# A change to a kernel

A Trainium2 kernel in raw Bass. Each change is traced through the code before it is run; then its result is given, and at the end why.

## The inputs

From the reference program:

~~~python
kernel_name = 'mk_prb_d2_jaxref_r8_79cd21'
~~~

The reference program's inputs, by name, type and shape:

~~~text
L0_attn_hidden_states: float32 [4, 1024, 128]
L0_attn_Wq: float32 [128, 1024]
L0_attn_bq: float32 [1024]
L0_attn_Wk: float32 [128, 1024]
L0_attn_bk: float32 [1024]
L0_attn_Wv: float32 [128, 1024]
L0_attn_bv: float32 [1024]
L0_attn_Wb: float32 [128, 16]
L0_attn_bb: float32 [16]
L0_attn_Wfd: float32 [128, 16]
L0_attn_bfd: float32 [16]
L0_attn_fast_decay_bias: float32 [16]
L0_attn_Wsd: float32 [128, 16]
L0_attn_bsd: float32 [16]
L0_attn_slow_decay_bias: float32 [16]
L0_attn_Wfg: float32 [128, 16]
L0_attn_bfg: float32 [16]
L0_attn_Wsg: float32 [128, 16]
L0_attn_bsg: float32 [16]
L0_attn_Wg: float32 [128, 1024]
L0_attn_bg: float32 [1024]
L0_attn_onorm_w: float32 [64]
L0_attn_Wo: float32 [1024, 128]
L0_attn_bo: float32 [128]
L0_attn_resonance_flux: float32 []
L0_ffn_w_gate: float32 [352, 128]
L0_ffn_w_up: float32 [352, 128]
L0_ffn_w_down: float32 [128, 352]
L1_attn_y: float32 [2, 256, 128]
L1_attn_Wq: float32 [128, 128]
L1_attn_Wk: float32 [128, 128]
L1_attn_Wv: float32 [128, 128]
L1_attn_Wp: float32 [128, 128]
L1_attn_bp: float32 [128]
L1_ffn_Wg: float32 [128, 8]
L1_ffn_bg: float32 [8]
L1_ffn_W1: float32 [8, 128, 512]
L1_ffn_b1: float32 [8, 512]
L1_ffn_W2: float32 [8, 512, 128]
L1_ffn_b2: float32 [8, 128]
~~~

## The kernel

This version passes the check below. Parts that the changes do not touch are left out, as marked.

~~~python
from contextlib import ExitStack
import concourse.bass as bass
import numpy as np
from concourse import mybir
F32 = mybir.dt.float32
BF16 = mybir.dt.bfloat16
ALU = mybir.AluOpType
ACT = mybir.ActivationFunctionType
AX = mybir.AxisListType.X
ds = bass.ds
P = 128
D = 128
B, L = 4, 1024
T = B * L // P
H0, DK = 16, 64
HD = H0 * DK
INNER = 352
BLOCK = 16
H1, D1 = 16, 8
E1, HID = 8, 512
NT = T + E1 - 1
WROW = HID + HID + HID // P + D
LN_EPS = 1e-5
TB = L // P
STEPS = 4
MASKED = -1e30
BOUND = 0.99 * DK
SUB = 16
NB = P // SUB
LEVELS = 3
I32 = mybir.dt.int32
EXPONENT = 0x7F800000
ROUNDER = 1.5 * 2 ** 22
TIES_DOWN = 1.0 - 2.0 ** -22
class Count:
    def __init__(self, eng, sem, per=0):
        self.eng, self.sem, self.per, self.base, self.n = eng, sem, per, 0, 0
    def start(self, i):
        self.base, self.n = i * self.per, 0
    def done(self, ins):
        self.n += 1
        ins.then_inc(self.sem, 1)
    def link(self, ins):
        self.done(ins)
        self.eng.wait_ge(self.sem, self.base + self.n)
    def end(self):
        assert self.n == self.per, (self.n, self.per)
def layer_kernel(nc, a, out):
    ctx = ExitStack()
    with ctx:
        def sem(name):
            return ctx.enter_context(nc.semaphore(name))
        def sb(name, shape, dt=F32, scope=ctx):
            return scope.enter_context(nc.sbuf_tensor(name, shape, dt))
        def dram(name, shape):
            return nc.dram_tensor(name, shape, F32, kind="Internal").ap()
        proj_s = dram("proj_s", (B * L, 4 * HD))
# ... lines 58 to 64 stand in the diff
        l_s = dram("l_s", (H0, NB, T, 2, SUB))
        cf_s = dram("cf_s", (2, 4, H0 // 2, NB, T, SUB))
        pc_s = dram("pc_s", (2, T, H0 // 2, 4))
        res_s = dram("res_s", (P, T * D))
        xs_s = dram("xs_s", (NT * P, D))
        ys_s = dram("ys_s", (NT * P, D))
        bias_s = nc.dram_tensor("bias_s", (3, 4 * HD), BF16, kind="Internal").ap()
        qk_s = nc.dram_tensor("qk_s", (2, 3, P, B * L), BF16, kind="Internal").ap()
        banks = ctx.enter_context(nc.psum_tensor("banks", [P, 8 * 512], F32))
        bank = [banks[:, 512 * n:512 * n + 512] for n in range(8)]
        res = sb("res", [P, T, D])
        ident = sb("ident", [P, P])
        ones_row = sb("ones_row", [1, P])
        stats = sb("stats", [P, 4, T])
        rf_c = sb("rf_c", [P, 1])
        capped_flag = sb("capped_flag", [1, 1], mybir.dt.int32)
        rf_abs = sb("rf_abs", [P, 1])
        one_rf = sb("one_rf", [P, 1])
        bmask = sb("bmask", [P, NB])
        halves = sb("halves", [P, LEVELS, 2])
        half4 = sb("half4", [P, 2, 4])
        bnx = sb("bnx", [P, B, 2])
        bmin = sb("bmin", [P, 1])
        sU = ExitStack()
        gu = sb("gu", [P, 4, T, SUB], scope=sU)
        sA = ExitStack()
        xnT = sb("xnT", [P, B * L], scope=sA)
        s1 = ExitStack()
        fc = sb("fc", [P, T * D], scope=s1)
        xn = sb("xn", [P, T, D], scope=s1)
        xq = sb("xq", [P, T, D], scope=s1)
        fa = sb("fa", [P, T * D], scope=s1)
        above_fa = sb("above_fa", [P, T * D], scope=s1)
        fsc = sb("fsc", [P, 2, T * D // BLOCK], scope=s1)
        NW = 6 * P + INNER
        wraw = sb("wraw", [P, NW], scope=s1)
        wqt = sb("wqt", [P, NW], scope=s1)
        wguT = sb("wguT", [P, 2, 3 * P], scope=s1)
        wdT = sb("wdT", [P, 3, P], scope=s1)
        xqT = sb("xqT", [P, 2, P], scope=s1)
        silu_g = sb("silu_g", [P, 2, INNER], scope=s1)
        hid = sb("hid", [P, 2, INNER], scope=s1)
        hq = sb("hq", [P, 2, INNER], scope=s1)
        hqT = sb("hqT", [P, 2, 3, P], scope=s1)
        fc_top = fc[:, T * D - NW:T * D]
        sW = ExitStack()
        wproj = sb("wproj", [P, 4 * HD], scope=sW)
        gates = sb("gates", [5 * H0, B * L], scope=sW)
        ones3 = sb("ones3", [P, P], BF16, scope=sW)
        wgate = sb("wgate", [P, 5 * H0], scope=sW)
        bgate = sb("bgate", [5 * H0, 3], scope=sW)
        beta_row = sb("beta_row", [P, 2 * H0], scope=sW)
        sb_tok = sb("sb_tok", [P, T, H0], scope=sW)
        bias_p = sb("bias_p", [P, 4 * HD // P], scope=sW)
        bias_r = sb("bias_r", [P, 2, 4 * HD // P], scope=sW)
        bias_h = sb("bias_h", [P, 3, 4 * HD // P], BF16, scope=sW)
        sW.close()
        s1.close()
        s2 = ExitStack()
        bias3 = sb("bias3", [P, 4 * HD], BF16, scope=s2)
        prj_sq = sb("prj_sq", [P, 3, HD], scope=s2)
        prj = sb("prj", [P, 4, 4 * HD], scope=s2)
        prj_n = sb("prj_n", [P, 2, 2, 2 * H0], scope=s2)
        prj_f = sb("prj_f", [P, T, 3 * H0], scope=s2)
        prj_eps = sb("prj_eps", [P, 1], scope=s2)
        vv = sb("vv", [P, T, H0], scope=s2)
        s2.close()
        sA.close()
        SPARE = 3792
# ... lines 134 to 137 left out
        rb = sb("rb", [P, 2 * NB, T, SUB], scope=sG)
        pb = sb("pb", [P, T, 4], scope=sG)
        pball = sb("pball", [P, NB * T * 4], scope=sG)
        cend = sb("cend", [P, 2, T, SUB], scope=sG)
        gam = sb("gam", [P, 2, T, SUB], scope=sG)
        pq = sb("pq", [P, NB, T, 4], scope=sG)
# ... lines 144 to 148 left out
        ssa = sb("ssa", [P, 2, H0, 2 * SUB], scope=sG)
# ... lines 150 to 366 left out
        nblk_out = [sem(f"nblk_out{n}") for n in range(2)]
# ... lines 368 to 373 left out
        nb_in = sem("nb_in")
# ... lines 375 to 434 left out
        again = [gu_in, p_std, ka_turned, kt_kept, ss_mm, ss_kept, pb_set, pb_out, pball_in, gate_set, gate_out, cc_set, nb_in, inv_set, inv_out, pc_in, zero_set, lm_set, kq_turned, kq_kept, sq_set, nrm_mm, nrm_set, nrm_out, cf_kept, cv_set, kq_mm, g_mm2, half_set, st_set, g_kept, y_mm, ny_set, am_mm, a_kept, kc_set, z_mm] + x_mm + x_set + u_mm
# ... lines 436 to 455 left out
            dve.tensor_scalar(mean, tot, 1.0 / D, LN_EPS, ALU.mult, ALU.add).then_inc(var_done, 1)
            dve.wait_ge(std_done, layer + 1)
            c.link(dve.reciprocal(rstd, tot))
            c.link(dve.tensor_tensor(dst[:, :, :], dst[:, :, :], rstd.unsqueeze(2).to_broadcast([P, T, D]), ALU.mult))
        FP = T // 2
        gate2, up2 = (banks[:, 512 * n:512 * n + 1024].rearrange("p (y w) -> p y w", y=2)[:, :, 0:INNER] for n in (1, 3))
        down2 = banks[:, 512 * 6:512 * 8].rearrange("p (y w) -> p y w", y=2)[:, :, 0:D]
        turn2 = banks[:, 512 * 6:512 * 8].rearrange("p (y w) -> p y w", y=2)[:, :, P:4 * P]
        STEPS1 = B * H1 // 2
        A_UNITS = [(t, c) for t in range(TB) for c in ((1, 0) if t >= 4 else (0,))]
        B_UNITS = [(j, c) for j in range(TB) for c in ((0, 1) if j < 4 else (1,))]
        UNITS, LAG = len(A_UNITS), 3
        def schedule(s):
            for k in range(UNITS):
                if k == 2:
                    yield "m", s - 1, 0
                if k == 3:
                    yield "t", s - 3, 0
                yield "a", s, k
                if k < LAG:
                    yield "b", s - 2, UNITS - LAG + k
                else:
                    yield "b", s - 1, k - LAG
                if k >= UNITS - TB:
                    yield "v", s - 2, k - (UNITS - TB)
        program = [x for s in range(STEPS1 + 3) for x in schedule(s) if 0 <= x[1] < STEPS1]
        ring = [x for x in program if x[0] in "amb"]
        place = {x: n for n, x in enumerate(ring)}
        def slot(x):
            return place[x] % 3
        def slot_of(x):
            return banks[:, 1024 * slot(x):1024 * slot(x) + 1024].rearrange("p (e w) -> p e w", e=2)
        def wait_slot(eng, x):
            if place[x] >= 3:
                kind, s, k = ring[place[x] - 3]
                if kind == "a":
                    eng.wait_ge(a_read, UNITS * s + k + 1)
                elif kind == "m":
                    eng.wait_ge(m_read, s + 1)
                else:
                    eng.wait_ge(b_read, UNITS * s + k + 1)
        def a_width(k):
            t, c = A_UNITS[k]
            return min(512, (t + 1) * P - 512 * c)
        def b_span(k):
            j, c = B_UNITS[k]
            return max(P * j, 512 * c), 512 * c + 512
        def prob_at(j):
            return sum(TB - x for x in range(j)) * P
        def round_blocks(dve, c, src, n, y, step, sc):
            def blocks(x):
                return x.rearrange("p (n k) -> p n k", k=BLOCK)
            scale, inv = sc[:, 0, 0:n], sc[:, 1, 0:n]
            c.link(dve.tensor_reduce(scale, blocks(src), AX, ALU.max, apply_absolute_value=True))
            c.link(dve.tensor_scalar(scale, scale, 1.0 / 6.0, 1e-12, ALU.mult, ALU.max))
            c.link(dve.reciprocal(inv, scale))
            c.link(dve.scalar_tensor_tensor(out=blocks(y), in0=blocks(src), scalar=TIES_DOWN, in1=inv.unsqueeze(2).to_broadcast([P, n, BLOCK]), op0=ALU.mult, op1=ALU.mult))
            c.link(dve.tensor_scalar(step.bitcast(I32), y.bitcast(I32), EXPONENT, None, ALU.bitwise_and))
            c.link(dve.tensor_scalar(step, step, 1.0, ROUNDER, ALU.max, ALU.mult))
            c.link(dve.tensor_tensor(y, y, step, ALU.add))
            return dve.tensor_tensor(y, y, step, ALU.subtract)
        def scaled(eng, y, n, sc, dst):
            def blocks(x):
                return x.rearrange("p (n k) -> p n k", k=BLOCK)
            return eng.tensor_tensor(blocks(dst), blocks(y), sc[:, 0, 0:n].unsqueeze(2).to_broadcast([P, n, BLOCK]), ALU.mult)
        PAIR = 2 * INNER
        NPB = PAIR // BLOCK
        def pair_of(buf, p):
            return buf[:, PAIR * (p % 2):PAIR * (p % 2) + PAIR]
        def scales_of(p):
            return fsc[:, :, NPB * (p % 2):NPB * (p % 2) + NPB]
        PT = T // 8
        inv_mem = res[:, :, :].rearrange("p t d -> p (t d)")
        nb = inv_mem[:, 0:PT * SUB * SUB].rearrange("p (t n) -> p t n", t=PT)
        tb = inv_mem[:, PT * SUB * SUB:2 * PT * SUB * SUB].rearrange("p (t n) -> p t n", t=PT)
        tt = inv_mem[:, 2 * PT * SUB * SUB:3 * PT * SUB * SUB].rearrange("p (t n) -> p t n", t=PT)
        iprod = inv_mem[:, 3 * PT * SUB * SUB:3 * PT * SUB * SUB + PT * (SUB - 1) * (SUB - 1)]
        PART_AT = (2, 2, 1, 1, 1, 1, 1, 1)
        INVERSE = ((1, 2, 3), (4, 5, 6), (7, 8), (9,), (10,), (11,), (12,), (13,), (14,), (15,))
        GROUPS = 4 * T
        MASKS, ZERO_AT = 9, 22
        TILE_IN = 16 * (6 + 5 * NB)
        def first(k):
            return k // 4 % TB == 0
        def later(k):
            return sum(not first(j) for j in range(k + 1))
        def heads(k):
            g = k % 4
            return [(m, 4 * g + m, slice(64 * (m % 2), 64 * (m % 2) + 64), m // 2) for m in range(4)]
        def inverse_of(k, lv):
            if lv == 0:
                return xc0[:, k // 4 % 2, 4 * (k % 4):4 * (k % 4) + 4, :]
            return (xc1, xc2, tw)[lv - 1][:, k % 2, :, :]
        def slot4(k):
            return bank[4 * (k % 2):4 * (k % 2) + 4]
        HALVES = (slice(0, 64), slice(64, 128))
        ssm0 = ssm[:, 0, 0, :]
        xs0 = ssm[:, 0, 1:3, :].rearrange("p y (e n) -> p y e n", e=2)
        def products0(k, half_):
            return slot4(k)[3 - half_][:, 0:64]
        def updates0(k):
            return slot4(k)[3][:, 64:128]
        def quarters(lv):
            return [(0, HALVES[0], HALVES[1])] if lv == LEVELS - 1 else [(b, HALVES[b], HALVES[b]) for b in range(2)]
        def products(k, lv, b):
            at = (0, 256)[lv - 1]
            return slot4(k)[b][:, at:at + 4 * (SUB << lv)]
        def updates(k, lv, b):
            at = (128, 0)[lv - 1]
            return slot4(k)[b][:, at:at + 4 * (SUB << lv)]
        def span4(k, first_bank, banks_):
            at = 512 * (4 * (k % 2) + first_bank)
            return banks[:, at:at + 512 * banks_]
        def chunk_sync(sp):
            pj = proj_s.rearrange("(t p) n -> t p n", p=P)
            def load_part(c):
# ... lines 572 to 580 stand in the diff
                    sp.dma_start(blk_s[PT * c:PT * c + PT, kind, :, :, :, :].rearrange("t h j s o -> (h j) t (s o)"), src).then_inc(inv_out, 16)
            ms = mem_s.rearrange("(t p) n -> t p n", p=P)
            def load_tokens(i):
                n = i % 2
                sp.dma_start(qkv_t[:, n, :], pj[i, :, 0:3 * HD]).then_inc(tile_in[n], 16)
            def load_left(i):
                n = i % 2
                for m in range(2):
                    for j in range(NB):
                        sp.dma_start(lt_[32 * m + 2 * j:32 * m + 2 * j + 2, n, :, SUB * j:SUB * j + SUB], l_s[8 * m:8 * m + 8, j, i, :, :].rearrange("g k o -> k g o")).then_inc(tile_in[n], 16)
            def load_blocks(i):
                n = i % 2
                sp.dma_start(xc0[:, n, :, :], blk_s[i, 0, :, :, :, :].rearrange("h j s o -> (j s) h o")).then_inc(tile_in[n], 16)
                for m in range(4):
                    for b in range(2):
                        at = 32 * m + SUB * b
                        for half_ in range(2):
                            sp.dma_start(xt0[at:at + SUB, n, :, half_, 32 * b + SUB:32 * b + 2 * SUB], blk_s[i, 1, m:H0:4, 4 * half_ + 2 * b + 1, :, :].rearrange("g s o -> s g o"))\
                                .then_inc(tile_in[n], 16)
                for j in range(NB):
                    sp.dma_start(blk[SUB * j:SUB * j + SUB, n, :, SUB * j:SUB * j + SUB], blk_s[i, 2, :, j, :, :].rearrange("h s o -> s h o")).then_inc(tile_in[n], 16)
            def load_right(i):
                n = i % 2
                for m in range(2):
                    sp.dma_start(rt_[32 * m:32 * m + 16, n, :, :].rearrange("r g (j s) -> r (g j) s", s=SUB),
                                 r_s[8 * m:8 * m + 8, :, :, i, :].rearrange("g j r s -> r (g j) s")).then_inc(tile_in[n], 16)
            def load_ends(i):
                n = i % 2
                for e in range(2):
                    sp.dma_start(cft[e:64:2, n, :].rearrange("p (j o) -> p j o", o=SUB), cf_s[e, :, :, :, i, :].rearrange("k g j o -> (k g) j o")).then_inc(tile_in[n], 16)
            for e in range(2):
                for k, src in enumerate((gates_s[H0 + e:2 * H0:2, :], gates_s[2 * H0 + e:3 * H0:2, :], vnorm_s[e:H0:2, :])):
                    for b in range(B):
                        sp.dma_start(bd[64 * e:64 * e + 64, k, b, :], src[:, b * L:b * L + L].rearrange("h (c o) -> h c o", c=TB)).then_inc(bd_in, 16)
            for i in range(2):
                load_tokens(i)
            load_part(0)
            sp.wait_ge(pb_set, 1)
            sp.dma_start(pb_s.rearrange("h j n -> (h j) n"), pb[:, :, :].rearrange("p t q -> p (t q)")).then_inc(pb_out, 16)
            sp.wait_ge(pb_out, 16)
            for h in range(H0):
                sp.dma_start(pball[NB * h:NB * h + NB, :], pb_s[h, :, :].rearrange("j n -> (j n)").partition_broadcast(NB))\
                    .then_inc(pball_in, 16)
            sp.dma_start(blk_s[:, 2, :, :, :, :].rearrange("t h j s o -> (h j) t (s o)"),
                         gl[:, :, 2:2 + SUB, :].rearrange("p t s o -> p t (s o)")).then_inc(gate_out, 16)
            sp.dma_start(l_s.rearrange("h j t k o -> (h j) t (k o)"), gl[:, :, 0:2, :].rearrange("p t k o -> p t (k o)")).then_inc(gate_out, 16)
            store_part(0)
            sp.wait_ge(gate_out, 32)
            sp.wait_ge(lm_set, MASKS)
            for i in range(2):
                load_left(i)
            sp.wait_ge(gate_set, 1)
            sp.dma_start(r_s[:, :, 0:NB, :, :].rearrange("h j r t s -> (h j) (r t s)"), rb[:, 0:NB, :, :].rearrange("p r t s -> p (r t s)")).then_inc(gate_out, 16)
            sp.wait_ge(inv_out, 32)
            sp.wait_ge(zero_set, 3)
            for i in range(2):
                load_blocks(i)
            sp.wait_ge(gate_set, 2)
            sp.dma_start(r_s[:, :, NB:2 * NB, :, :].rearrange("h j r t s -> (h j) (r t s)"), rb[:, NB:2 * NB, :, :].rearrange("p r t s -> p (r t s)")).then_inc(gate_out, 16)
            sp.wait_ge(gate_out, 64)
            for i in range(2):
                load_right(i)
            sp.wait_ge(gate_set, 3)
            for e in range(2):
                for k, src in enumerate((gam[:, 0], gam[:, 1], cend[:, 0], cend[:, 1])):
                    sp.dma_start(cf_s[e, k].rearrange("g j t o -> (g j) (t o)"), src[64 * e:64 * e + 64].rearrange("p t o -> p (t o)")).then_inc(gate_out, 16)
            for e in range(2):
                sp.dma_start(pc_s[e].rearrange("t g q -> g t q"), pq[64 * e:64 * e + 64:NB, NB - 1, :, :]).then_inc(gate_out, 16)
            sp.wait_ge(gate_out, 16 * 14)
            for i in range(2):
                load_ends(i)
            for e in range(2):
                sp.dma_start(pcb[64 * e:64 * e + 64, :], pc_s[e, :, :, :].rearrange("t h q -> (t h q)").partition_broadcast(64)).then_inc(pc_in, 16)
            end_phase(sp)
            load_part(1)
            def store_tile(i):
                sp.wait_ge(o_set, 4 * i + 4)
                sp.dma_start(ms[i, :, :], o_sb[:, i % 2, :]).then_inc(o_kept, 16)
            for i in range(2, T):
                c = i // PT
                if i % PT == 0:
                    store_part(c)
                store_tile(i - 2)
                sp.wait_ge(av_mm, 4 * i - 4)
                sp.wait_ge(s_new, 4 * i - 4)
                load_tokens(i)
                load_right(i)
                load_left(i)
                if i % PT == 0:
                    sp.wait_ge(inv_out, 32 * (c + 1))
                load_blocks(i)
                load_ends(i)
                if i % PT == 0 and c + 1 < T // PT:
                    load_part(c + 1)
            sp.dma_start(res[:, :, :].rearrange("p t d -> p (t d)"), res_s).then_inc(res_in, 16)
            store_tile(T - 2)
            sp.wait_ge(av_mm, GROUPS - 4)
            sp.wait_ge(kc_set, GROUPS - 4)
            sp.wait_ge(cv_set, GROUPS - 4)
            sp.dma_start(wout, a["Wo"].rearrange("(c p) d -> p c d", p=P)).then_inc(ld4, 16)
            sp.dma_start(bout, a["bo"].partition_broadcast(P)).then_inc(ld4, 16)
            for e in range(2):
                sp.dma_start(onw[DK * e:DK * e + DK, :], a["onorm_w"].rearrange("(d a) -> d a", a=1)).then_inc(ld4, 16)
            store_tile(T - 1)
            sp.wait_ge(o_kept, 16 * T)
            end_phase(sp)
        def chunk_pool(pool):
            for x in ffn_sems + ln_sems + bias_sems:
                pool.sem_clear(x)
            pool.memset(half[:, :], 0.0).then_inc(lm_set, 1)
            pool.memset(umask[:, :], 1.0).then_inc(lm_set, 1)
            pool.wait_ge(lm_set, 2)
            pool.memset(half[0:64, 0:1], 1.0).then_inc(lm_set, 1)
            pool.wait_ge(lm_set, 3)
            pool.memset(half[64:128, 1:2], 1.0).then_inc(lm_set, 1)
            pool.wait_ge(lm_set, 4)
            pool.affine_select(out=umask[:, :], in_=umask[:, :], compare_op=ALU.is_ge, fill=0.0, base=0,
                               pattern=[[1, P]], channel_multiplier=-1).then_inc(lm_set, 1)
            for n in range(2):
                pool.memset(lt_[:, n, :, :], 0.0).then_inc(lm_set, 1)
            pool.memset(ssm[:, :, :, :], 0.0).then_inc(lm_set, 1)
            pool.memset(sqr[:, :, :, :, :], 0.0).then_inc(lm_set, 1)
# ... lines 703 to 709 stand in the diff
                if i in (ZERO_AT + 2, ZERO_AT + 4):
                    y = (i - ZERO_AT) // 2 - 1
                    pool.memset((blk[:, :, :, :].rearrange("p n h t -> p (n h t)"), xt0[:, :, :, :, :].rearrange("p n g q t -> p (n g q t)"))[y], 0.0).then_inc(zero_set, 1)
            for n in range(2):
                pool.wait_ge(nblk_out[n], 16 * (T // 2))
            end_phase(pool)
            pool.memset(S_t[:, :, :], 0.0).then_inc(zero_set, 1)
            pool.memset(ttw[:, :, :, :], 0.0).then_inc(zero_set, 1)
            bs = Count(pool, bx_set)
            bs.link(pool.memset(bx[:, 0, :, :, :], 0.0))
            for j in range(2):
                bs.link(pool.memset(bx[:, 0, j, j, :], 1.0))
            def bound_step(t):
                if t == 0:
                    pool.wait_ge(bd_in, 16 * 6 * B)
                old, new = bx[:, t, :, :, :], bx[:, t + 1, :, :, :]
                bs.link(pool.tensor_tensor(bt[:, :, :, :], old, bd[:, 0:2, :, t].unsqueeze(2).to_broadcast([P, 2, 3, B]), ALU.mult))
                bs.link(pool.tensor_tensor(bt[:, :, 2, :], bt[:, :, 2, :], bd[:, 2, :, t].unsqueeze(1).to_broadcast([P, 2, B]), ALU.add))
                for j in range(2):
                    bs.link(pool.tensor_scalar(new[:, j], bt[:, 1 - j], rf_abs[:, 0:1], None, ALU.mult))
                bs.link(pool.tensor_tensor(new, new, bt[:, :, :, :], ALU.add))
            def lower_half(k, lv):
                y, w = k % 2, SUB << lv
                if lv == 0:
                    pool.wait_ge(tile_in[k // 4 % 2], TILE_IN * (k // 8 + 1))
                else:
                    pool.wait_ge(tw_set[lv - 1], k + 1)
                    pool.wait_ge(half_set, 3 * k + lv)
                if k >= 2:
                    if lv + 1 < LEVELS:
                        pool.wait_ge(tw_set[lv + 1], k - 1)
                    else:
                        pool.wait_ge(am_mm, k - 1)
                if lv == LEVELS - 1:
                    pool.tensor_copy(tw[0:64, k % 2, :, 0:w], xc2[0:64, k % 2, :, :])
                pool.tensor_scalar(inverse_of(k, lv + 1)[:, :, w:2 * w], inverse_of(k, lv), halves[:, lv, 1:2], None, ALU.mult).then_inc(half_set, 1)
            def gate_scores(k):
                pool.wait_ge(a_kept, k + 1)
                pool.wait_ge(g_kept, k + 1)
                if k >= 1:
                    pool.wait_ge(av_mm, k)
                pool.tensor_tensor(ag[:, :, :], ah[:, k % 2, :, 0:P], gt_sb[:, k % 2, :, :], ALU.mult).then_inc(ag_set, 1)
            def scale_values(k):
                i, g = k // 4, k % 4
                pool.wait_ge(cf_kept, i + 1)
                if k >= 2:
                    pool.wait_ge(z_mm, k - 1)
                pool.tensor_tensor(nycv[:, k % 2, :, P:2 * P].rearrange("p h (m v) -> p h m v", m=2),
                                  cf[:, i % 2, 32:64].rearrange("p (m h) -> p h m", m=2)[:, 4 * g:4 * g + 4, :].unsqueeze(3).to_broadcast([P, 4, 2, DK]),
                                  qkv_t[:, i % 2, 2 * HD + 256 * g:2 * HD + 256 * g + 256].rearrange("p (h v) -> p h v", v=DK).unsqueeze(2).to_broadcast([P, 4, 2, DK]),
                                  ALU.mult).then_inc(cv_set, 1)
            def square_state(k):
                g = k % 4
                if first(k):
                    return
                st = S_t[:, 2 * g:2 * g + 2, :].rearrange("p h v -> p (h v)")
                pool.wait_ge(s_new, k - 3)
                if later(k - 1):
                    pool.wait_ge(sq_set, later(k - 1))
                pool.tensor_tensor(sqs[:, :], st, st, ALU.mult).then_inc(sqs_set, 1)
            def copy_keys(k):
                i, g = k // 4, k % 4
                pool.wait_ge(tile_in[i % 2], TILE_IN * (i // 2 + 1))
                if k >= 2:
                    pool.wait_ge(am_mm, k - 1)
                pool.tensor_copy(stk[:, k % 2, :, P:P + DK], qkv_t[:, i % 2, HD + 256 * g:HD + 256 * g + 256].rearrange("p (h v) -> p h v", v=DK)).then_inc(kc_set, 1)
            for k in range(GROUPS + 1):
                if k < GROUPS:
                    lower_half(k, 0)
# ... lines 779 to 790 left out
        def chunk_pe(pe):
# ... lines 792 to 839 left out
            def factors(k):
# ... lines 841 to 845 left out
                for m, h, r, p in heads(k):
                    rows = slice(32 * (m % 2), 32 * (m % 2) + 16)
                    last = pe.matmul(cols(bk[2 + m % 2], p), rt_[rows, n, h // 2, :], lt_[rows, n, h // 2, :], start=True, stop=True)
                last.then_inc(g_mm2, 1)
            def lower(k, lv):
# ... lines 851 to 859 left out
                if lv == 0:
                    for half_, rows in enumerate(HALVES):
                        last = pe.matmul(products0(k, half_), ssm0[rows, :], inverse_of(k, 0)[rows, :, :].rearrange("p h c -> p (h c)"), start=True, stop=True)
                for m, h, r, p in heads(k) if lv else ():
                    for out_, rows, right in quarters(lv):
                        last = pe.matmul(products(k, lv, out_)[right, w * m:w * m + w], ssm[rows, lv, m, right], inverse_of(k, lv)[rows, m, :], start=True, stop=True)
                last.then_inc(x_mm[lv], 1)
            def update(k, lv):
# ... lines 868 to 871 left out
                else:
                    for half_, rows in enumerate(HALVES):
                        last = pe.matmul(updates0(k)[rows, :], xt0[:, k // 4 % 2, k % 4, half_, :], xs0[:, k % 2, 1 - half_, :], start=True, stop=True)
                for m, h, r, p in heads(k) if lv else ():
                    turned = ttw[:, k % 2, m, :]
                    for out_, rows, right in quarters(lv):
# ... lines 878 to 961 left out
        def chunk_act(act):
# ... lines 963 to 973 left out
            def keep_key_blocks(i):
                n = i % 2
                if i >= 2:
                    act.wait_ge(nblk_out[n], 16 * (i // 2))
                for y in range(2):
                    act.wait_ge(ss_mm, 2 * i + y + 1)
                    for q in range(4):
                        rows = slice(32 * q, 32 * q + 32)
                        act.copy(ssa[rows, n, 8 * y:8 * y + 8, :].rearrange("p (h e) t -> p e h t", e=2),
                                 banks[rows, 1024 + 1024 * y:2048 + 1024 * y].rearrange("p (e h t) -> p e h t", e=2, t=P)[:, :, :, rows]).then_inc(ss_kept, 1)
# ... lines 984 to 998 left out
            def mask_keys(k, lv):
# ... lines 1000 to 1004 left out
                for q in range(P // (2 * w)):
                    rows, right = slice(2 * w * q, 2 * w * q + w), slice(2 * w * q + w, 2 * w * q + 2 * w)
                    if lv == 0:
                        dst = ssm0[rows, :].rearrange("p (k e b r) -> p e k b r", k=2, e=2, b=2)[:, :, :, q % 2, :]
                    else:
                        dst = ssm[rows, lv, :, right].rearrange("p (k e) t -> p e k t", e=2)
                    last = act.copy(dst, both[rows, :, :, right])
                last.then_inc(masked[lv], 1)
            def keep_lower(k, lv):
                act.wait_ge(x_mm[lv], k + 1)
                if lv:
                    act.wait_ge(u_mm[lv - 1], k + 1)
                elif k >= 2:
                    act.wait_ge(u_mm[LEVELS - 1], k - 1)
                if lv == 0:
                    for m in range(4):
                        rows, own = slice(32 * m, 32 * m + 32), slice(SUB * m, SUB * m + SUB)
                        last = act.copy(xs0[rows, k % 2, :, own], span4(k, 2, 2).rearrange("p (e c) -> p e c", e=2)[rows, :, own])
                for out_, rows, right in quarters(lv) if lv else ():
                    last = act.copy(xs[right, k % 2, 0:4 * (SUB << lv)], products(k, lv, out_)[right, :])
                last.then_inc(x_set[lv], 1)
            def keep_factors(k):
                if k % 4 == 0:
                    i = k // 4
                    act.wait_ge(g_mm2, k + 1)
                    if i >= 2:
                        act.wait_ge(o_set, 4 * i - 4)
                    act.copy(cf[:, i % 2, :], slot4(k)[2][:, 256:320]).then_inc(cf_kept, 1)
            def keep_states(k):
                act.wait_ge(y_mm, k + 1)
                if k >= 2:
                    act.wait_ge(z_mm, k - 1)
                    act.wait_ge(qs_mm, k - 1)
                act.mul(nycv[:, k % 2, :, 0:P].rearrange("p (k e) t -> p e k t", e=2),
                        span4(k, 2, 2).rearrange("p (e c) -> p e c", e=2)[:, :, 0:256].rearrange("p e (k t) -> p e k t", t=P), -1.0).then_inc(ny_set, 1)
            def keep_solved(k):
                act.wait_ge(am_mm, k + 1)
                if k >= 2:
                    act.wait_ge(z_mm, k - 1)
                    act.wait_ge(ag_set, k - 1)
                    act.wait_ge(qs_mm, k - 1)
                act.copy(ah[:, k % 2, :, :].rearrange("p (q e) t -> p q (e t)", e=2),
                         span4(k, 0, 2).rearrange("p (q c) -> p q c", q=2)[:, :, 0:2 * (P + DK)]).then_inc(a_kept, 1)
            act.wait_ge(lm_set, MASKS)
            keep_turned(0)
            keep_factors(0)
            for k in range(GROUPS + 1):
                new, old, more = k < GROUPS, k >= 1, k + 1 < GROUPS
                if old:
                    keep_solved(k - 1)
                if new:
                    for lv in range(LEVELS):
                        mask_keys(k, lv)
                    keep_lower(k, 0)
                    keep_lower(k, 1)
                    keep_states(k)
                    keep_lower(k, 2)
                if more:
                    keep_turned(k + 1)
                    keep_factors(k + 1)
            act.wait_ge(nrm_mm, 1)
            act.activation(bnx[:, :, :].rearrange("p b j -> p (b j)"), bank[0][:, 0:2 * B], ACT.Sqrt).then_inc(bn_root, 1)
            end_phase(act)
        def chunk_dve(dve, seq):
            dve.wait_ge(gu_in, 16 * 4 * H0)
            seq.link(dve.memset(cc[:, 0, :, :, 0:2], 0.0))
            seq.link(dve.memset(cc[:, 0, 0, :, 0:1], 1.0))
            seq.link(dve.memset(cc[:, 0, 1, :, 1:2], 1.0))
            for t in range(SUB):
                w = 2 + t
                src, dst = cc[:, t % 2], cc[:, (t + 1) % 2]
                fd_, sd_ = (gu[:, k, :, t].unsqueeze(2).to_broadcast([P, T, w]) for k in range(2))
                fg_, sg_ = (gu[:, k, :, t].unsqueeze(2).to_broadcast([P, T, w + 1]) for k in (2, 3))
                seq.link(dve.tensor_tensor(ca[:, 0, :, 0:w], src[:, 0, :, 0:w], fd_, ALU.mult))
                seq.link(dve.tensor_tensor(ca[:, 1, :, 0:w], src[:, 1, :, 0:w], sd_, ALU.mult))
                seq.link(dve.scalar_tensor_tensor(out=dst[:, 0, :, 0:w], in0=ca[:, 1, :, 0:w], scalar=rf_c[:, 0:1], in1=ca[:, 0, :, 0:w], op0=ALU.mult, op1=ALU.add))
                seq.link(dve.scalar_tensor_tensor(out=dst[:, 1, :, 0:w], in0=ca[:, 0, :, 0:w], scalar=rf_c[:, 0:1], in1=ca[:, 1, :, 0:w], op0=ALU.mult, op1=ALU.add))
                seq.link(dve.tensor_copy(dst[:, :, :, w], one_rf[:, 0:1].unsqueeze(2).to_broadcast([P, 2, T])))
                seq.link(dve.tensor_tensor(ca[:, 0, :, 0:w + 1], dst[:, 0, :, 0:w + 1], fg_, ALU.mult))
# ... lines 1084 to 1090 stand in the diff
                seq.link(dve.memset(tb[:, :, 0:SUB * SUB:SUB + 1], 1.0))
            def inverse_row(c, s_):
                rows, lower_ = tb.rearrange("p t (s o) -> p t s o", o=SUB), nb.rearrange("p t (s o) -> p t s o", o=SUB)
                sh = [P, PT, s_, s_]
                pr = iprod[:, 0:PT * s_ * s_].rearrange("p (t k j) -> p t k j", k=s_, j=s_)
                seq.link(dve.tensor_tensor(pr, lower_[:, :, s_, 0:s_].unsqueeze(2).to_broadcast(sh), rows[:, :, 0:s_, 0:s_].rearrange("p t j k -> p t k j"), ALU.mult))
                if s_ < SUB - 1:
                    seq.link(dve.tensor_reduce(rows[:, :, s_, 0:s_], pr, AX, ALU.add, negate=True))
                else:
                    dve.tensor_reduce(rows[:, :, s_, 0:s_], pr, AX, ALU.add, negate=True).then_inc(inv_set, 1)
            def end_inverse(c):
                dve.wait_ge(inv_set, 2 * c + 1)
                dve.tensor_copy(tt.rearrange("p t (s o) -> p t s o", o=SUB), tb.rearrange("p t (s o) -> p t o s", o=SUB)).then_inc(inv_set, 1)
            def invert(c):
                begin_inverse(c)
                for s_ in range(1, SUB):
                    inverse_row(c, s_)
                end_inverse(c)
            last = cc[:, SUB % 2]
            for m in range(2):
                seq.link(dve.tensor_copy(pb[:, :, 2 * m:2 * m + 2], last[:, m, :, 0:2]))
            dve.tensor_copy(glc[:, :, :, :], gl[:, :, 0:2, :]).then_inc(pb_set, 1)
            dve.wait_ge(pb_set, 1)
            invert(0)
            dve.wait_ge(pball_in, 16 * H0)
            pv = pball[:, :].rearrange("p (j t q) -> p j t q", j=NB, q=4)
            wide = [P, T, SUB]
            seq.link(dve.memset(rb[:, 0:2, :, :], 0.0))
            for j in range(NB):
                for m in range(2):
                    out_ = rb[:, 2 * (j + 1) + m, :, :] if j < NB - 1 else cend[:, m]
                    r_ = last[:, m, :, 2:2 + SUB]
                    if j == 0:
                        seq.link(dve.tensor_scalar(out_, r_, bmask[:, 0:1], None, ALU.mult))
                        continue
                    prev = [rb[:, 2 * j + k, :, :] for k in range(2)]
                    seq.link(dve.tensor_tensor(ca[:, 0, :, 0:SUB], prev[0], pv[:, j, :, 2 * m].unsqueeze(2).to_broadcast(wide), ALU.mult))
                    seq.link(dve.tensor_tensor(ca[:, 1, :, 0:SUB], prev[1], pv[:, j, :, 2 * m + 1].unsqueeze(2).to_broadcast(wide), ALU.mult))
                    seq.link(dve.tensor_tensor(ca[:, 0, :, 0:SUB], ca[:, 0, :, 0:SUB], ca[:, 1, :, 0:SUB], ALU.add))
                    seq.link(dve.scalar_tensor_tensor(out=out_, in0=r_, scalar=bmask[:, j:j + 1], in1=ca[:, 0, :, 0:SUB], op0=ALU.mult, op1=ALU.add))
                if j == NB // 2 - 2:
                    dve.tensor_copy(pq[:, 0, :, :], pv[:, 0, :, :]).then_inc(gate_set, 1)
            dve.tensor_copy(one_rf[:, :], one_rf[:, :]).then_inc(gate_set, 1)
            dve.wait_ge(gate_set, 1)
            q4 = [P, T, 2, 2]
            for j in range(1, NB):
                v = pq[:, j - 1, :, :].rearrange("p t (i k) -> p t i k", k=2)
                pj_ = pv[:, j, :, :].rearrange("p t (i k) -> p t i k", k=2)
                for k in range(2):
                    seq.link(dve.tensor_tensor(y4[:, k], pj_[:, :, :, k:k + 1].to_broadcast(q4), v[:, :, k:k + 1, :].to_broadcast(q4), ALU.mult))
                seq.link(dve.tensor_tensor(pq[:, j, :, :], y4[:, 0].rearrange("p t i k -> p t (i k)"), y4[:, 1].rearrange("p t i k -> p t (i k)"), ALU.add))
            own = ca[:, :, :, :].rearrange("p m t c -> p (m t c)")[:, 0:(NB - 1) * 4 * T].rearrange("p (j n) -> p j n", j=NB - 1)
            flat = yp[:, :, :].rearrange("p t q -> p (t q)")
            seq.link(dve.tensor_tensor(own, pq[:, 0:NB - 1, :, :].rearrange("p j t q -> p j (t q)"), bmask[:, 1:NB].unsqueeze(2).to_broadcast([P, NB - 1, 4 * T]), ALU.mult))
            seq.link(dve.tensor_reduce(flat, own.rearrange("p j n -> p n j"), AX, ALU.add))
            seq.link(dve.tensor_scalar(yp[:, :, 0:4:3], yp[:, :, 0:4:3], bmask[:, 0:1], None, ALU.add))
            for m in range(2):
                seq.link(dve.tensor_tensor(ca[:, 0, :, 0:SUB], glc[:, :, 0, :], yp[:, :, m].unsqueeze(2).to_broadcast(wide), ALU.mult))
                seq.link(dve.tensor_tensor(ca[:, 1, :, 0:SUB], glc[:, :, 1, :], yp[:, :, 2 + m].unsqueeze(2).to_broadcast(wide), ALU.mult))
                seq.link(dve.tensor_tensor(gam[:, m], ca[:, 0, :, 0:SUB], ca[:, 1, :, 0:SUB], ALU.add))
            dve.tensor_copy(one_rf[:, :], one_rf[:, :]).then_inc(gate_set, 1)
            end_phase(dve)
            dve.wait_ge(lm_set, MASKS)
            dve.wait_ge(zero_set, 5)
            ch = Count(dve, v_tile)
            def keep_scores(k):
                dve.wait_ge(kq_mm, k + 1)
                dve.wait_ge(masked[LEVELS - 1], k + 1)
                if k >= 2:
                    dve.wait_ge(am_mm, k - 1)
                dve.tensor_tensor(stk[:, k % 2, :, 0:P].rearrange("p (k e) t -> p e k t", e=2),
                                  span4(k, 0, 2).rearrange("p (e k w t) -> p e k w t", e=2, w=2, t=P)[:, :, :, 1, :],
                                  umask[:, :].unsqueeze(1).unsqueeze(1).to_broadcast([P, 2, 2, P]), ALU.mult).then_inc(st_set, 1)
            def keep_gates(k):
                g, n = k % 4, k // 4 % 2
# ... lines 1166 to 1172 left out
            def keep_update(k, lv):
# ... lines 1174 to 1185 left out
                for out_, rows, right in quarters(lv) if lv else ():
# ... lines 1187 to 1193 left out
            def turn_inverse(k, lv):
# ... lines 1195 to 1197 left out
                at = [slice(2 * SUB * b, 2 * SUB * b + 2 * SUB) for b in range(4)]
# ... lines 1199 to 1268 left out
            for k in range(GROUPS + 1):
# ... lines 1270 to 1292 left out
                if new:
                    sum_squares(k)
                    part, q = k // 16 + 1, k % 16
                    if part < T // PT:
# ... lines 1297 to 1314 left out
        def _(sp):
# ... lines 1316 to 1319 left out
            for m, w in enumerate(("w_gate", "w_up")):
                for c in range(3):
                    rows = min(P, INNER - P * c)
                    sp.dma_start(wraw[0:rows, (3 * m + c) * P:(3 * m + c + 1) * P],
                                 a[w][P * c:P * c + rows, :]).then_inc(ld1, 16)
# ... lines 1325 to 1344 left out
            for i in range(T):
# ... lines 1346 to 1348 left out
                for n in range(4 * i, min(4 * i + 4, 4 * H0)):
                    k, h = n // H0, n % H0
                    row = NB * (H0 // 2 * (h % 2) + h // 2)
                    sp.dma_start(gu[row:row + NB, k, :, :], gates_s[(k + 1) * H0 + h, :].rearrange("(t j o) -> j t o", j=NB, o=SUB)).then_inc(gu_in, 16)
# ... lines 1353 to 1411 left out
            def load_pairs(r, some=range(12)):
# ... lines 1413 to 1415 left out
                for e in range(2):
                    for m in range(6):
                        if 6 * e + m not in some:
                            continue
                        rows = slice(64 * e + D1 * m, 64 * e + D1 * m + D1)
                        for z, level, dst in ((0, of_q[m], q_parts[rows, n, :, :]), (1, of_k[m], k_parts[rows, n, :, :])):
# ... lines 1422 to 1550 left out
        def _(pe):
# ... lines 1552 to 1733 left out
            def for_maxima(s, k):
# ... lines 1735 to 1739 left out
                for e in range(2):
                    rows = slice(64 * e, 64 * e + 64)
                    last = pe.matmul(at[:, e, 0:w], q_parts[rows, n, m, t * P:t * P + P], k_parts[rows, n, m, 512 * c:512 * c + w], start=True, stop=(c != t // 4))
# ... lines 1743 to 1753 left out
            def for_weights(s, k):
# ... lines 1755 to 1759 left out
                for e in range(2):
                    rows = slice(64 * e, 64 * e + 64)
                    last = pe.matmul(at[:, e, 0:end - first], k_parts[rows, n, m, P * j:P * j + P], q_less[rows, s % 2, first:end], start=True, stop=True)
# ... lines 1763 to 1998 left out
        def _(dve):
# ... lines 2000 to 2040 left out
            seq.link(dve.tensor_reduce(bmask[:, :], ident[:, :].rearrange("p (h j) -> p j h", j=NB), AX, ALU.add))
# ... lines 2042 to 2343 left out
~~~

## The check

Each version is built for the chip and then run in the instruction-level simulator with its race detector on. The run must end, and the outputs must be finite and agree with the reference within bounds. A version can fail by a data race, a semaphore race, a deadlock, NaN or inf, wrong values, a read of memory that it has not written, or a refusal by the build. The simulator fills memory that was never written with NaN and refuses most reads of bytes that still belong to an earlier tile.

## Change 1, to the kernel above

~~~diff
--- before.py
+++ after.py
@@ -58,7 +58,7 @@
         gates_s = dram("gates_s", (5 * H0, B * L))
         mem_s = dram("mem_s", (B * L, HD))
         vnorm_s = dram("vnorm_s", (H0, B * L))
-        nblk_s = dram("nblk_s", (T, NB // 2, 2 * SUB, H0, 2 * SUB))
+        nblk_s = dram("nblk_s", (NB, T, SUB, H0, 2 * SUB))
         blk_s = dram("blk_s", (T, 3, H0, NB, SUB, SUB))
         pb_s = dram("pb_s", (H0, NB, T * 4))
         r_s = dram("r_s", (H0, NB, 2 * NB, T, SUB))
@@ -572,9 +572,8 @@
                 for n in range(2):
                     sp.wait_ge(nblk_out[n], 16 * (PT // 2) * (c + 1))
                 for j in range(NB):
-                    q, part_ = j // 2, slice(SUB * (j % 2), SUB * (j % 2) + SUB)
-                    for t in range(PT):
-                        sp.dma_start(nb[j:P:NB, t, :].rearrange("h (s o) -> h s o", o=SUB), nblk_s[PT * c + t, q, part_, :, part_].rearrange("s h o -> h s o")).then_inc(nb_in, 16)
+                    part_ = slice(SUB * (j % 2), SUB * (j % 2) + SUB)
+                    sp.dma_start(nb[j:P:NB, :, :].rearrange("h t (s o) -> h (t s) o", o=SUB), nblk_s[j, PT * c:PT * c + PT, :, :, part_].rearrange("t s h o -> h (t s) o")).then_inc(nb_in, 16)
             def store_part(c):
                 sp.wait_ge(inv_set, 2 * c + 2)
                 for kind, src in ((0, tb), (1, tt)):
@@ -703,7 +702,7 @@
             for i in range(T):
                 n = i % 2
                 pool.wait_ge(ss_kept, 8 * i + 8)
-                pool.dma_start(nblk_s[i].rearrange("q r h o -> (q r) (h o)"), ssa[:, n, :, :].rearrange("p h o -> p (h o)")).then_inc(nblk_out[n], 16)
+                pool.dma_start(nblk_s[:, i].rearrange("j s h o -> j s (h o)"), ssa[:, n, :, :].rearrange("(j s) h o -> j s (h o)", j=NB)).then_inc(nblk_out[n], 16)
                 if i == ZERO_AT:
                     pool.wait_ge(gate_out, 32)
                     pool.memset(cft[:, :, :], 0.0).then_inc(zero_set, 1)
@@ -1084,7 +1083,7 @@
                 seq.link(dve.tensor_tensor(ca[:, 1, :, 0:w + 1], dst[:, 1, :, 0:w + 1], sg_, ALU.mult))
                 seq.link(dve.tensor_tensor(gl[:, :, 0:w + 1, t], ca[:, 0, :, 0:w + 1], ca[:, 1, :, 0:w + 1], ALU.add))
             def begin_inverse(c):
-                dve.wait_ge(nb_in, 16 * NB * PT * (c + 1))
+                dve.wait_ge(nb_in, 16 * NB * (c + 1))
                 if c:
                     dve.wait_ge(inv_out, 32 * c)
                 seq.link(dve.memset(tb, 0.0))
~~~

### Trace

1. The hunks, in order:
 - `nblk_s` goes from (32, 4, 32, 16, 32) to (8, 32, 16, 16, 32) in DRAM.
 - `load_part` replaces 32 DMAs per part by 8. It writes `nb` (in `res`), reads `nblk_s` and increments `nb_in`.
 - The `chunk_pool` store of `ssa[:, n]` now has a split partition axis on the SBUF side, and still increments `nblk_out[n]`.
 - `begin_inverse` waits for `16 * NB * (c + 1)` on `nb_in`.

2. Does the DRAM tensor still hold everything? The old size is 32·4·32·16·32 = 2,097,152 floats and the new size is 8·32·16·16·32 = 2,097,152. Step j is 262,144, step t is 8,192, step s is 512 and step h is 32. Tile i fills `[:, i]`, which is 8·16·512 = 65,536 elements. `ssa[:, n]` holds 128·512 = 65,536. The sizes agree.

3. Does the reader take the right diagonal block? `keep_key_blocks` copies `[:, :, :, rows]` with `rows` of 32 columns into those same 32 partitions. For j = 0 the wanted columns are 0:16. For j = 3 the partitions are 48:64, the second half of quadrant 1, so the columns are 16:32. For j = 7 they are also 16:32. `part_` gives exactly these. The intended meaning equals the old `[q, part_, :, part_]`.

4. Is the `(t s)` merge legal on both sides? In DRAM, t steps 8,192 = 16·512, so the pair becomes 64 steps of 512. In `nb[j:P:NB]`, t steps 256 and s steps 16, again 64 steps of 16. Both sides are (16, 64, 16). On the SBUF side dim 0 is the only partition dim, with a step of 8 partitions for 16 partitions. j = 0 reaches partitions 0, 8, ..., 120 and j = 7 reaches 7, ..., 127. The eight destinations are disjoint and cover `nb`. This access closes.

5. Does the new count match? Each part issues 8 DMAs of 16, so 128. c = 0 waits for 128, c = 3 for 512 and c = 7 for 1,024. The full total is needed at every part, so partial increments cannot satisfy it while only the needed parts are issued. `load_part(1)` comes after `store_part(0)`, which waits for `inv_set` 2; by then DVE has passed its c = 0 wait. Later parts follow the same way. No lost increment and no early wait is found.

6. Are the DRAM write and read ordered? `load_part(c)` waits on both `nblk_out[n]` for `16 * (PT // 2) * (c + 1)`. PT is 4, so c = 0 needs 32 on each, covering tiles 0 to 3. c = 7 needs 256 on each, all 32 tiles. Each tile still makes one DMA of 16. `keep_key_blocks` still waits for `nblk_out[n]` at `16 * (i // 2)` before reusing `ssa`. Ordering closes.

7. The store's source remains. `ssa` is `[P, 2, 16, 32]`, so one partition row is 1,024 floats. `ssa[:, n, :, :].rearrange("(j s) h o -> j s (h o)", j=NB)` has the dims [16 rows, 8], [1 row, 16], [1, 512]. Could j and s be folded back into one partition dim of 128? On the SBUF side alone they could, since 16·1 row equals the j step. The DRAM side has j at 262,144 and s at 512, and 16·512 = 8,192, so it cannot fold. The old line had `(q r)` in one dim on the DRAM side and whole partitions on the SBUF side.

8. What does a later dim of one row do? The Trainium skill's page "DMA: Bandwidth & Descriptors" states that an SBUF-side pattern whose non-leading dim steps whole partitions builds and runs but mis-addresses: the partition comes from dim 0 only, and later steps stay inside that partition's row. For tile 0, j = 0, s = 0 reads partition 0 correctly. s = 1 reads partition 0 at 4,096 bytes further on, past the 4 KiB row of `ssa`, instead of partition 1. s = 15 reads 61,440 bytes further on. For j = 7 only partition 112 is right. So 8 of 128 rows reach `nblk_s` correctly. The shape-register exemption named there concerns a destination, not this source.

9. What follows? `nb` feeds `inverse_row`, whose inverses go through `blk_s` to `xc0`, `xt0` and `blk`. Fifteen of sixteen rows per block would be neighbour data. Which tensors lie behind `ssa` is left out, so whether those bytes are finite, unwritten or being written cannot be settled. If the simulator uses flat indexing instead, the pattern gives the intended rows.

10. Weighing: layout, merge, counts and waits all close. The single fault is the SBUF source with two partition dims. By the addressing rule it corrupts the inverse blocks on every schedule, and wrong values are the likeliest sign. Unwritten or out-of-bounds reads, or a refusal, are the other possible signs. The forecast is a failure by wrong values, with real doubt over whether the simulator models the rule.

Verdict before the run: it gives wrong values (chance of passing: 42 in 100).

### Result

The version was refused by the build.

~~~text
AssertionError: Cannot rearrange SBTensorHandle or PSumTensorHandle across different partitions
  line 2340, in kernel: layer_kernel(nc, a, out)
  line 1448, in layer_kernel: @block.gpsimd
  line 1488, in _: chunk_pool(pool)
  line 705, in chunk_pool: pool.dma_start(nblk_s[:, i].rearrange("j s h o -> j s (h o)"), ssa[:, n, :, :].rearrange("(j s) h o -> j s (h o)", j=NB)).then_inc(nblk_out[n], 16)
~~~

## Trying a fix

Step 7 has the fault: its view `"(j s) h o -> j s (h o)"` splits the partition dim of `ssa`, which line 705 of the message refuses. A repair needs one partition dim per store: eight stores of 16 partitions, each worth 16, so every `nblk_out` wait must count `NB` DMAs per tile.

~~~diff
--- before.py
+++ after.py
@@ -571,5 +571,5 @@
             def load_part(c):
                 for n in range(2):
-                    sp.wait_ge(nblk_out[n], 16 * (PT // 2) * (c + 1))
+                    sp.wait_ge(nblk_out[n], 16 * NB * (PT // 2) * (c + 1))
                 for j in range(NB):
                     part_ = slice(SUB * (j % 2), SUB * (j % 2) + SUB)
@@ -703,5 +703,6 @@
                 n = i % 2
                 pool.wait_ge(ss_kept, 8 * i + 8)
-                pool.dma_start(nblk_s[:, i].rearrange("j s h o -> j s (h o)"), ssa[:, n, :, :].rearrange("(j s) h o -> j s (h o)", j=NB)).then_inc(nblk_out[n], 16)
+                for j in range(NB):
+                    pool.dma_start(nblk_s[j, i, :, :, :].rearrange("s h o -> s (h o)"), ssa[SUB * j:SUB * j + SUB, n, :, :].rearrange("p h o -> p (h o)")).then_inc(nblk_out[n], 16)
                 if i == ZERO_AT:
                     pool.wait_ge(gate_out, 32)
@@ -711,5 +712,5 @@
                     pool.memset((blk[:, :, :, :].rearrange("p n h t -> p (n h t)"), xt0[:, :, :, :, :].rearrange("p n g q t -> p (n g q t)"))[y], 0.0).then_inc(zero_set, 1)
             for n in range(2):
-                pool.wait_ge(nblk_out[n], 16 * (T // 2))
+                pool.wait_ge(nblk_out[n], 16 * NB * (T // 2))
             end_phase(pool)
             pool.memset(S_t[:, :, :], 0.0).then_inc(zero_set, 1)
@@ -974,5 +975,5 @@
                 n = i % 2
                 if i >= 2:
-                    act.wait_ge(nblk_out[n], 16 * (i // 2))
+                    act.wait_ge(nblk_out[n], 16 * NB * (i // 2))
                 for y in range(2):
                     act.wait_ge(ss_mm, 2 * i + y + 1)
~~~

Each store now takes 16 whole partitions into 16 rows of `nblk_s[j, i]`, so nothing splits the partition dim. A tile adds 128 to `nblk_out[n]`; the waits reach 256 per part, 128 per reuse of `ssa` and 2,048 at the end. Tile i + 2 is still stored only after ACT saw tile i land. The risks are a left-out wait with the old count and a build limit on the merged load; both seem small. Chance of passing: 86 in 100.

The patched version passed the check.

The run confirms that stores of whole partitions build and that the scaled waits hold together, though it tested no hunk alone; the patched version was not run on a chip. The patch cures the fault. "Needs" is too strong for "eight stores": the layout of `nblk_s` is another place to mend. The loads stay at 64 DMAs instead of 256, but the stores rise from 32 to 256, so the single store per tile is given up and the two together come to 320 DMAs, against 288 before the change.

## Why change 1 failed

The case turns on a rule that the message gives: a `rearrange` of an SBTensorHandle or PSumTensorHandle may not divide or cross its partitions. The check fires while the Pool block is traced, so no semaphore, count or value plays a part. Before the change the store used `"p h o -> p (h o)"` on `ssa`, which kept all 128 partitions as one dim, and the DRAM side merged `(q r)` to match it.

On a chip. The build refuses this version, so no program exists and nothing reaches a chip.

The trace in hindsight. Step 7 reached the right expression and step 8 the right property, two dims over partitions. Step 8 then took from the DMA page that such a pattern "builds and runs". The message disagrees for this view, which the builder refuses. Step 9 carried data through an access that is never built, and step 10 ranked wrong values above a refusal that it named only as another sign. Step 9 is also wrong to send the inverses to `blk`: `store_part` writes kinds 0 and 1 of `blk_s`, which `xc0` and `xt0` read, while `blk` reads kind 2, which is stored from `gl`.

Step 7 asked only whether the two sides fold, not whether the builder lets dim 0 be split at all. The printed code gives a hint: the other SBUF and PSUM rearranges shown, such as `"p t q -> p (t q)"` and `"h t (s o) -> h (t s) o"`, leave dim 0 whole. Blocks of partitions are reached by slices such as `nb[j:P:NB, :, :]`, and the patched version reaches the blocks of `ssa` in the same way.

Steps 4 and 5, on the merged load and its count, hold: the patched version keeps both as they were.

To carry over. When a DRAM scratch layout is changed to merge DMAs, check that the SBUF side of each DMA still keeps its partition axis as one unsplit dim 0. On an SBTensorHandle or PSumTensorHandle, a `rearrange` that splits it is refused by this builder before addressing or values matter.
